# A change to a kernel

A Trainium2 kernel in raw Bass. Each change is traced through the code before it is run; then its result is given, and at the end why.

## The inputs

From the reference program:

~~~python
kernel_name = 'mk_adj_preln_d2_adj_r2_45198a'
_drawn_inputs = setup_inputs
def setup_inputs(seed: int=0):
    np.random.seed(seed)
    _w = jnp.asarray
    def _rec_inputs():
        import jax
        import jax.numpy as jnp
        _gk = jax.random.key(seed)
        x = -0.000929 + 1 * jax.random.normal(jax.random.fold_in(_gk, 1), (4096, 128), jnp.float32)
        _a = jax.random.bernoulli(jax.random.fold_in(_gk, 2), 0.000488281, (4096, 4096))
        _a = jnp.logical_or(_a, jnp.swapaxes(_a, -1, -2))
        _a = jnp.logical_or(_a, jnp.eye(4096, dtype=bool))
        adj = _a.astype(jnp.int32)
        return (x, adj)
    x, adj = _rec_inputs()
    def _L0_gnn_setup():
        import jax, jax.numpy as jnp
        import numpy as np
        from jax import lax
        N = 4096
        D = 128
        CHUNK = 128
        key = jax.random.key(seed)
        k1, k2 = jax.random.split(key)
        x = jax.random.normal(k1, (N, D), dtype=jnp.float32)
        adj = jax.random.randint(k2, (N, N), 0, 2, dtype=jnp.int32)
        return {'x': x, 'adj': adj}
    _L0_gnn_all = _L0_gnn_setup()
    _L0_gnn_in = {k: v for k, v in _L0_gnn_all.items() if k in ()}
    del _L0_gnn_all
    def _L1_gnn_setup():
        import jax, jax.numpy as jnp
        import numpy as np
        N = 6144
        IN_DIM = 128
        OUT_DIM = 128
        LR_SLOPE = 0.01
        NEG_INF = -9e+16
        key = jax.random.key(seed)
        k1, k2, k3, k4 = jax.random.split(key, 4)
        emb_mat = jax.random.normal(k1, (N, IN_DIM), dtype=jnp.float32)
        adj_mat = jax.random.randint(k2, (N, N), 0, 2, dtype=jnp.int32)
        W = jax.random.normal(k3, (OUT_DIM, IN_DIM), dtype=jnp.float32) * (2.0 / (IN_DIM + OUT_DIM)) ** 0.5
        a = jax.random.normal(k4, (2 * OUT_DIM, 1), dtype=jnp.float32) * (2.0 / (2 * OUT_DIM + 1)) ** 0.5
        return {'emb_mat': emb_mat, 'adj_mat': adj_mat, 'W': W, 'a': a}
    _L1_gnn_all = _L1_gnn_setup()
    _L1_gnn_in = {k: v for k, v in _L1_gnn_all.items() if k in ('W', 'a')}
    del _L1_gnn_all
    return {'x': x, 'adj': adj, 'L1_gnn_W': _L1_gnn_in['W'], 'L1_gnn_a': _L1_gnn_in['a']}
def setup_inputs(seed=0):
    import zlib
    import numpy as np
    out = dict(_drawn_inputs(seed))
    spreads = {}
    factors = {}
    for name, (base, spread) in spreads.items():
        noise = np.random.default_rng([zlib.crc32(name.encode()), seed]).standard_normal(out[name].shape)
        drawn = base * np.exp(spread * noise) if base else spread * noise
        out[name] = jnp.asarray(drawn.astype(out[name].dtype))
    for name, factor in factors.items():
        out[name] = (out[name] * factor).astype(out[name].dtype)
    return out
~~~

## The kernel

This version passes the check below. Parts that the changes do not touch are left out, as marked.

~~~python
import concourse.bass as bass
from concourse import mybir
from contextlib import ExitStack
import itertools
F32, I32 = mybir.dt.float32, mybir.dt.int32
BF16, F16 = mybir.dt.bfloat16, mybir.dt.float16
ALU = mybir.AluOpType
ACT = mybir.ActivationFunctionType
AX = mybir.AxisListType.X
P = 128
N = 4096
T = N // P
D = 128
HALF = N // 2
GROUPS = 256
BITS = N // GROUPS
LEVELS = 3
SLOTS = 16
BLOCKS = 5
EDGES = BLOCKS * P
SHARE = BLOCKS - 1
MOST = 4
GBLOCKS = SHARE * MOST + 1
E2 = EDGES + 2
ROWLEN = D + 2
EW = D + 1
NEG_SLOPE = 0.01
EPS = 1e-5
HMAX = 64.0
BIG = 1e30
MASKED = -9e16
PAIRS = T // 2
OFF = 0.375
BASE = OFF * OFF
GROUPED = (1, 1, 2, 2, 2, 2, 2, 2, 1, 1)
GROUP_PAIRS = [list(range(sum(GROUPED[:g]), sum(GROUPED[:g + 1]))) for g in range(len(GROUPED))]
GROUP_OF = [g for g, n in enumerate(GROUPED) for _ in range(n)]
BACK = {2: [0], 3: [1], 15: [12], 16: [13], 17: [14], 18: [15], **{p + 3: [p] for p in range(2, 12)}}
EARLY = 2
SQ = 2
LAST = 22
C_ID, C_TRI, C_ROW1, C_IOTA, C_G = 0, P, 2 * P, 3 * P, 3 * P + EDGES
C_PB = C_G + GROUPS
C_S = C_PB + BLOCKS * MOST
C_P1 = C_S + SLOTS
C_SHIFT = C_P1 + 1
C_TRI2 = C_SHIFT + P
C_E0 = C_TRI2 + P
C_DW = C_E0 + 1
C_DC = C_DW + P
DIAGW = GROUPS + T - 1
C_BASE = C_DC + DIAGW
CONSTS = C_BASE + MOST
# ... lines 54 to 75 left out
    def __init__(self, eng, sem):
        self.eng, self.sem, self.n, self.seen = eng, sem, 0, 0
        eng.sem_inc(sem)
        eng.sem_clear(sem)
    def did(self, ins):
        ins.then_inc(self.sem, 1)
        self.n += 1
        return self.n
    def need(self, n):
        if self.seen < n:
            self.eng.wait_ge(self.sem, n)
            self.seen = n
    def then(self, ins):
        self.need(self.did(ins))
    def wait(self):
        self.need(self.n)
def build(nc, x, adj, W, a, consts, out, h_rows, e_rows):
    ctx = ExitStack()
    with ctx:
        def sb(name, shape, dt=F32):
            return ctx.enter_context(nc.sbuf_tensor(name, shape, dt))
        def ps(name, cols):
            return ctx.enter_context(nc.psum_tensor(name, [P, cols], F32))
        def sem(name):
            return ctx.enter_context(nc.semaphore(name))
        cst = sb("cst", [P, CONSTS])
        ident = cst[:, C_ID:C_ID + P]
# ... lines 103 to 115 left out
        cut_w = sb("cut_w", [P, 2, P], F16)
        adj_in = sb("adj_in", [P, 2, N], I32)
        mask = sb("mask", [P, 2, 2, N], BF16)
        X = sb("X", [P, T, D])
        H = sb("H", [P, T, D])
        EN = sb("EN", [P, T, D + 2])
        G = sb("G", [P, 2, GBLOCKS, EW])
# ... lines 123 to 152 left out
        V = sb("V", [P, T, 20], F16)
        NV = sb("NV", [P, MOST, 20], F16)
        ge_s = sb("ge_s", [P, MOST, E2], F16)
        kpos = sb("kpos", [P, MOST * BLOCKS])
        onehot = sb("onehot", [P, MOST * BLOCKS, SLOTS])
        pick = sb("pick", [P, MOST * BLOCKS, SLOTS])
        lastm = sb("lastm", [P, MOST * BLOCKS])
        cut = sb("cut", [P, 2 * MOST, EDGES], BF16)
        scan = sb("scan", [P, EDGES])
        scanT = sb("scanT", [P, 2, BLOCKS, P])
        S = sb("S", [P, 2, 2, BLOCKS, P])
        agg = sb("agg", [P, 2, D])
        h1p = sb("h1p", [P, 2, D])
        h1Tp = sb("h1Tp", [P, 2, P])
        h1, h1T = h1p[:, 0, :], h1Tp[:, 0, :]
        WX = sb("WX", [P, D + 2])
        Wsb = sb("Wsb", [P, D])
        asb = sb("asb", [P, 2])
        work = adj_in[:, :, :].rearrange("p q n -> p (q n)").bitcast(F32)
        G_last = work[:, 0:(2 * SHARE + 1) * EW].rearrange("p (b d) -> p b d", d=EW)
        work = work[:, 0:12 * EDGES].rearrange("p (k q e) -> p k q e", k=6, q=2)
        z, exp_pos, exp_neg, prob = (work[:, k] for k in range(4))
        probT = work[:, 4].rearrange("p q (b d) -> p q b d", b=BLOCKS)
        outside = work[:, 5]
        mid = sb("mid", [P, T])
        reach = sb("reach", [P, T])
        zmax = sb("zmax", [P, 1])
# ... lines 180 to 188 left out
        O = sb("O", [P, 2, D])
# ... lines 190 to 198 left out
        e_wide = adj_in[:, 1, :].bitcast(F32)
        t_all = H[:, :, :].rearrange("p t d -> p (t d)")
        by_tile = lambda buf, t: buf.rearrange("p (r t) -> p t r", t=T)[:, bass.ds(t, 1), :].rearrange("p a r -> p (a r)")
        aggT = h1T
        front_ps = ps("front_ps", 1024)
        key_ps = front_ps[:, 0:512]
        emb_ps = front_ps[:, 512:1024]
        list_ps = ps("list_ps", 512)
        gt_ps = ps("gt_ps", 1024)
        back_ps = ps("back_ps", 1024)
        seg_ps = ps("seg_ps", 512)
        LB = list_ps[:, 8:8 + 20 * BLOCKS * MOST].rearrange("p (b v) -> p b v", v=20)
        above_ps = list_ps[:, 8 + 20 * BLOCKS * MOST:8 + 20 * (BLOCKS + 1) * MOST].rearrange("p (u v) -> p u v", v=20)
        tb_ps = [back_ps, front_ps]
        seg2 = seg_ps[:, 0:2 * D].rearrange("p (u d) -> p u d", u=2)
        cst_in, x_in, w_in = sem("cst_in"), [sem(f"x_in{c}") for c in range(4)], sem("w_in")
# ... lines 215 to 219 left out
        counted, start_made, spans_made = sem("counted"), sem("start_made"), sem("spans_made")
        lists_made, lists_taken = sem("lists_made"), sem("lists_taken")
        idx_ready = sem("idx_ready")
        cut_made, cut_saved = sem("cut_made"), sem("cut_saved")
        gathered = [[sem(f"gathered{q}_{b}") for b in range(GBLOCKS)] for q in range(2)]
        gt_made, scanned = sem("gt_made"), sem("scanned")
        back_made, back_saved = sem("back_made"), sem("back_saved")
        ends_made, seg_made, seg_taken = sem("ends_made"), sem("seg_made"), sem("seg_taken")
        x1_stats, std1_made, rstd1_made, h1_made, h1T_made, h1T_saved = (sem("x1_stats"), sem("std1_made"), sem("rstd1_made"), sem("h1_made"), sem("h1T_made"), sem("h1T_saved"))
        emb_made, emb_saved, emb_stored = sem("emb_made"), sem("emb_saved"), [sem("emb_stored0"), sem("emb_stored1")]
        std0_made = sem("std0_made")
        stats0, h0_made, h0_made2, h0_stored = sem("stats0"), sem("h0_made"), sem("h0_made2"), sem("h0_stored")
        wx_ps_made, wx_saved = sem("wx_ps_made"), sem("wx_saved")
# ... lines 233 to 241 left out
        def settled(eng, who):
            eng.sem_inc(passed[who])
# ... lines 244 to 260 left out
        def wait(eng, s, value):
            if isinstance(value, int) and value <= 0:
                return
            eng.wait_ge(s, value)
        def span(g):
            return GROUP_PAIRS[g][0] * 2, len(GROUP_PAIRS[g]) * 2
        def closes(s):
            return next((g for g, pairs in enumerate(GROUP_PAIRS) if pairs[-1] == s), None)
        def back(s):
            return BACK.get(s, [])
        def place(t):
            g = GROUP_OF[t // 2]
            return g, t - span(g)[0]
        def rows(g, half):
            return G_last if half == 0 and g == len(GROUPED) - 1 else G[:, g % 2, :, :]
        def landed(g, b, half):
            use = lambda k, n: sum(1 for f in range(k) if f % 2 == g % 2 and b <= SHARE * span(f)[1])
            return 16 * (use(g + 1, 0) + (use(len(GROUPED), 0) if half else 0))
        def pair(buf, i, cols=slice(None)):
            return buf[:, bass.ds(i * 2, 2), cols] if len(buf.shape) == 3 else buf[:, bass.ds(i * 2, 2)]
        XC = 4
        TC = T // XC
        def flag(eng):
            eng.wait_ge(flag_made, 1)
            return eng.value_load(general[0:1, 0:1], min_val=0, max_val=1 << 20)
        def tile(buf, t, cols=slice(None)):
            return buf[:, bass.ds(t, 1), cols].rearrange("p a d -> p (a d)")
        @block.sync
        def _(sp):
# ... lines 290 to 296 left out
            def load_half(i, u, h):
                t = i * 2 + u
                wait(sp, signed, (t - 2) * 2 + h + 1)
                sp.dma_start(adj_in[:, u, h * HALF:(h + 1) * HALF],
                             tile(adj_v, t, slice(h * HALF, (h + 1) * HALF))).then_inc(adj_loaded[u][h], 16)
            def load(i):
                for u in range(2):
                    for h in range(2):
                        load_half(i, u, h)
# ... lines 306 to 313 left out
            def step(s):
                if s + 2 < PAIRS:
                    load(s + 2)
                if s == PAIRS - 2:
                    with nc.allow_non_contiguous_dma(reason="diagonal"):
                        sp.dma_start(diag[:, :], diag_v).then_inc(diag_in, 16)
                for e in back(s - 3):
                    sp.wait_ge(emb_saved, e + 1)
                    sp.dma_start(pair(e_v, e), pair(EN, e)).then_inc(emb_stored[e % 2], 16)
            for s in range(LAST):
# ... lines 324 to 343 left out
        def _(pool):
            pool.wait_ge(h0_stored, 16 * XC)
            def gather(table, width, half, g, blocks):
                for b in blocks:
                    k = (b // SHARE) * BLOCKS + b % SHARE if b < SHARE * span(g)[1] else span(g)[1] * BLOCKS - 1
                    pool.indirect_dma_start(out=rows(g, half)[:, b, 0:width], out_offset=None, in_=table,
                                            in_offset=bass.IndirectOffsetOnAxis(ap=idx[:, g, k:k + 1], axis=0)).then_inc(gathered[g % 2][b], 16)
            def fetch(table, width, half, g, freed):
                t0, n = span(g)
                for u in range(n):
                    if g >= 2:
                        old, m = span(g - 2)
                        pool.wait_ge(freed, old + min(u + (u == n - 1), m - 1) + 1)
                    settled(pool, "pool")
                    gather(table, width, half, g, range(SHARE * u, SHARE * (u + 1) + (u == n - 1)))
# ... lines 359 to 363 left out
            for q in range(2):
                pool.wait_ge(emb_stored[q], 16 * PAIRS // 2)
            for g in range(len(GROUPED)):
                fetch(e_rows, EW, 1, g, num_made)
        @block.scalar
        def _(act):
            def square(i, u, h):
                t = i * 2 + u
                act.wait_ge(adj_loaded[u][h], i * 16 + 16)
                wait(act, keys_made, t - 3)
                act.activation(mask[:, i % 2, u, h * HALF:(h + 1) * HALF], adj_in[:, u, h * HALF:(h + 1) * HALF], ACT.Square,
                               bias=minus_off[:, :], accum_out=tile(deg, t, slice(h, h + 1))).then_inc(signed, 1)
            def inverse(c):
                ts = slice(c * TC, (c + 1) * TC)
                act.wait_ge(stats0, c + 1)
                act.activation(std[:, ts], mv[:, ts, 1], ACT.Sqrt, bias=eps[:, :]).then_inc(std0_made, 1)
# ... lines 380 to 390 left out
            act.wait_ge(wx_ps_made, 1)
            act.activation(WX[:, :], emb_ps[:, 0:D + 2], ACT.Copy).then_inc(wx_saved, 1)
            for i in range(1, SQ):
                for u in range(2):
                    for h in range(2):
                        square(i, u, h)
            def save_scan(p, u):
                act.wait_ge(back_made, p * 2 + u + 1)
                wait(act, seg_made, p * 2 + u - 1)
                act.activation(scanT[:, u, :, :].rearrange("p b d -> p (b d)"), back_ps[:, 0:EDGES], ACT.Copy).then_inc(back_saved, 1)
            def save_cut(t):
                act.wait_ge(cut_made, t + 1)
                wait(act, scanned, t - 2 * MOST + 1)
                act.activation(cut[:, t % (2 * MOST), :], back_ps[:, 0:EDGES], ACT.Copy).then_inc(cut_saved, 1)
            def normalise(r):
                act.wait_ge(x1_stats, r + 1)
                act.activation(pair(std, r), mv1[:, :, 1], ACT.Sqrt, bias=eps[:, :]).then_inc(std1_made, 1)
                wait(act, h1T_made, r)
                for u in range(2):
                    ins = act.activation(h1p[:, u, :], tile(X, r * 2 + u), ACT.Relu, bias=nmr[:, bass.ds(r * 2 + u, 1)])
                ins.then_inc(h1_made, 1)
            def save_turned(e):
                act.wait_ge(h1T_made, e + 1)
                act.activation(h1Tp[:, :, :].rearrange("p u d -> p (u d)"), emb_ps[:, 0:2 * P], ACT.Copy).then_inc(h1T_saved, 1)
            def save_emb(e):
                act.wait_ge(emb_made, e + 1)
                act.wait_ge(rstd1_made, e + 1)
                for u in range(2):
                    ins = act.activation(tile(EN, e * 2 + u), emb_ps[:, u * (D + 2):(u + 1) * (D + 2)], ACT.Copy,
                                         scale=rstd[:, bass.ds(e * 2 + u, 1)])
                ins.then_inc(emb_saved, 1)
            def step(s):
                def squares(halves, when):
                    if when and s + SQ < PAIRS:
                        for u, h in halves:
                            square(s + SQ, u, h)
                late = s < EARLY
                ps, rs, es = back(s), back(s - 1), back(s - 2)
                cuts = range(*(lambda t0, n: (t0, t0 + n))(*span(closes(s)))) if closes(s) is not None else ()
                squares(((0, 0), (0, 1)), not late)
                if ps:
                    save_scan(ps[0], 0)
                if es:
                    save_turned(es[0])
                squares(((1, 0),), not late)
                if ps:
                    save_scan(ps[0], 1)
                squares(((1, 1),), not late)
                for p in ps[1:]:
                    save_scan(p, 0)
                    save_scan(p, 1)
                if rs:
                    normalise(rs[0])
                squares(((0, 0), (0, 1)), late)
                for t in cuts[:1]:
                    save_cut(t)
                if es:
                    save_emb(es[0])
                for t in cuts[1:]:
                    save_cut(t)
                squares(((1, 0), (1, 1)), late)
                for e in es[1:]:
                    save_turned(e)
                    save_emb(e)
                for r in rs[1:]:
                    normalise(r)
            for s in range(LAST):
                step(s)
            def mark_outside(t, u):
                if isinstance(t, int) and t >= T:
                    return
                wait(act, z_made, t - 1)
                act.activation(outside[:, u, :], iota_e[:, :], ACT.Square, bias=mid[:, bass.ds(t, 1)]).then_inc(c_out, 1)
                act.wait_ge(c_out, t + 1)
                act.activation(outside[:, u, :], outside[:, u, :], ACT.Relu, bias=reach[:, bass.ds(t, 1)], scale=BIG).then_inc(outside_made, 1)
            def tile1(t, u):
                if not isinstance(t, int) or t >= 1:
                    act.wait_ge(probT_made, t)
                    wait(act, num_made, t - 2)
                    act.activation(probT[:, 1 - u, :, :].rearrange("p b d -> p (b d)"), gt_ps[:, 0:EDGES], ACT.Copy).then_inc(probT_saved, 1)
                if not isinstance(t, int) or t < T:
                    act.wait_ge(m_made, t + 1)
                    wait(act, probs_made, t - 1)
# ... lines 474 to 484 left out
            with act.If(flag(act) > 0):
                with act.Fori(0, T) as t:
# ... lines 487 to 489 left out
                    act.wait_ge(gh1T_ps, t + 1)
                    act.activation(h1T, emb_ps[:, 0:P], ACT.Copy).then_inc(gh1T_saved, 1)
                with act.Fori(0, T) as t:
                    act.wait_ge(gmax1_made, t + 1)
                    act.activation(e_wide, e_wide, ACT.Exp, bias=neg_max[:, 0:1], accum_out=den[:, 0:1]).then_inc(gprob_made, 1)
        @block.vector
        def _(dve):
            def means(link, t):
                at = t % 4
                done = [link.did(dve.bn_stats(stat6[:, at + u, :], X[:, t + u, :])) for u in range(2)]
                for u in range(2):
                    link.need(done[u])
                    link.did(dve.bn_aggr(mv[:, t + u, :], stat6[:, at + u, :]))
            def scales(c):
                ts = slice(c * TC, (c + 1) * TC)
                dve.wait_ge(std0_made, c + 1)
                link.then(dve.reciprocal(rstd[:, ts], std[:, ts]))
                link.did(dve.scalar_tensor_tensor(nmr[:, ts], mv[:, ts, 0], -1.0, rstd[:, ts], ALU.mult, ALU.mult))
                link.wait()
                dve.sem_inc(scales0)
            def relu_norm(c):
                for t in range(c * TC, (c + 1) * TC):
                    link.did(dve.tensor_scalar(H[:, t, :], X[:, t, :], rstd[:, t:t + 1], nmr[:, t:t + 1], ALU.mult, ALU.add))
                link.wait()
                piece = H[:, c * TC:(c + 1) * TC, :].rearrange("p t d -> p (t d)")
                dve.tensor_scalar(piece, piece, 0.0, None, ALU.max).then_inc(h0_made2, 1)
            dve.memset(minus_off[:, :], -OFF)
            dve.memset(eps[:, :], EPS)
# ... lines 518 to 527 left out
            for k in range(BITS):
                dve.tensor_scalar(code_w[:, k, :], ident, float(2 ** (k + 10)), None, ALU.mult)
            dve.tensor_copy(key_row[:, :], cst[:, C_G:C_G + GROUPS])
            dve.tensor_copy(diag_w[:, :], cst[:, C_DW:C_DW + P])
            dve.tensor_copy(diag_c[:, :], cst[:, C_DC:C_DC + DIAGW])
            dve.memset(ones_b[:, :], 1.0).then_inc(cst_made, 1)
            dve.wait_ge(cst_made, 1)
            scales(XC - 1)
            def scan_max(p, u):
                t = p * 2 + u
                dve.wait_ge(gt_made, t + 1)
                dve.wait_ge(cut_saved, t + 1)
                wait(dve, back_made, t)
                dve.tensor_tensor_scan(scan[:, :], cut[:, t % (2 * MOST), :], gt_ps[:, 0:EDGES], 0.0, ALU.add, ALU.max).then_inc(scanned, 1)
            def row_ends(p, u, part):
                lo, hi = ((0, 3), (3, BLOCKS))[part]
                last = last_row[:, bass.ds(p * 2 + u, 1), lo:hi].rearrange("p a b -> p b a").broadcast_to([P, hi - lo, P])
                dve.wait_ge(lists_taken, GROUP_OF[p] + 1)
                wait(dve, seg_made, (p - 1) * 2)
                dve.tensor_tensor(S[:, p % 2, u, lo:hi, :], row1.rearrange("p (a r) -> p a r", a=1).broadcast_to([P, hi - lo, P]),
                                  last, ALU.is_equal).then_inc(ends_made, 1)
            def inverse_std(i):
                dve.wait_ge(std1_made, i + 1)
                dve.reciprocal(pair(rstd, i), pair(std, i)).then_inc(rstd1_made, 1)
            def residual(r):
                dve.wait_ge(seg_made, r * 2 + 2)
                dve.tensor_tensor(agg[:, :, :], seg2, pair(H, r), ALU.max).then_inc(seg_taken, 1)
                yield
                wait(dve, std1_made, r)
                dve.wait_ge(seg_taken, r + 1)
                link = Chain(dve, c_seg)
                link.did(dve.tensor_tensor(pair(X, r), pair(X, r), agg[:, :, :], ALU.add))
                yield
                link.wait()
                for u in range(2):
                    link.did(dve.bn_stats(stat6[:, u, :], tile(X, r * 2 + u)))
                    yield
                for u in range(2):
                    link.need(2 + u)
                    link.did(dve.bn_aggr(mv1[:, u, :], stat6[:, u, :]))
                    yield
                link.wait()
                dve.tensor_scalar(pair(nmr, r), mv1[:, :, 0], -1.0, None, ALU.mult).then_inc(x1_stats, 1)
                yield
            def read_keys(s):
                ps, es = back(s), back(s - 2)
                more = itertools.chain(*(residual(r) for r in back(s - 1)))
                go = lambda: next(more, None)
                g = closes(s)
                if s < PAIRS:
                    at = (s - GROUP_PAIRS[GROUP_OF[s]][0]) * 2
                    dve.wait_ge(keys_made, s * 2 + 2)
                    link = Chain(dve, c_keys)
                    keys = [key_ps[:, u * GROUPS:(u + 1) * GROUPS] for u in range(2)]
                    m = [link.did(dve.max(top[:, at + u, 0:8], keys[u])) for u in range(2)]
                    for u in range(2):
                        link.need(m[u])
                        m[u] = link.did(dve.match_replace(keys2[:, u, :], top[:, at + u, 0:8], keys[u], -1.0))
                    link.need(m[0])
                    link.did(dve.max(top[:, at, 8:16], keys2[:, 0, :]))
                    link.need(m[1])
                    dve.sem_inc(keys_taken)
                    m = link.did(dve.max(top[:, at + 1, 8:16], keys2[:, 1, :]))
                if ps:
                    scan_max(ps[0], 0)
                if g is not None:
                    t0, n = span(g)
                    w = n * SLOTS
                    take = slice(t0, t0 + n)
# ... lines 597 to 628 left out
                    for u in range(n):
                        link.need(m[u])
                        m[u] = link.did(dve.max(val[:, u, 8:16], cand2[:, u, :]))
                    go()
                    link.wait()
# ... lines 634 to 637 left out
                    with nc.allow_low_precision(reason="a count up to 16"):
                        link.did(dve.tensor_reduce(V[:, take, 18], valid[:, 0:n, :], AX, ALU.add))
                    link.wait()
                    dve.sem_inc(counted)
                for _ in more:
                    pass
                for e in es:
                    inverse_std(e)
                if ps:
                    scan_max(ps[0], 1)
                for p in ps[1:]:
                    for u in range(2):
                        scan_max(p, u)
            def spans(g):
                t0, n = span(g)
                take = slice(t0, t0 + n)
                dve.wait_ge(start_made, g + 1)
                wait(dve, cut_made, t0)
                link = Chain(dve, c_span)
                a = link.did(dve.tensor_tensor_scan(begin[:, 1:n], list_ps[:, 4:4 + n - 1], base[:, 1:n], 0.0, ALU.add, ALU.max))
                link.did(dve.tensor_copy(NV[:, 0:n, 0:19], above_ps[:, 0:n, 0:19]))
                link.need(a)
                a = link.did(dve.tensor_tensor(carry[:, 0:n], begin[:, 0:n], base[:, 0:n], ALU.subtract))
                link.need(a)
                b = link.did(dve.tensor_tensor(start[:, take], list_ps[:, 0:n], carry[:, 0:n], ALU.add))
                link.did(dve.scalar_tensor_tensor(V[:, take, 16], carry[:, 0:n], first_row, list_ps[:, 0:n], ALU.mult, ALU.add))
                link.need(b)
                for u in range(n):
                    ins = dve.tensor_scalar(ge_s[:, u, 2:E2], iota_e[:, :], start[:, t0 + u:t0 + u + 1], None, ALU.is_ge)
                    if u < n - 1:
                        link.did(ins)
                link.wait()
                ins.then_inc(spans_made, 1)
            def lists(s):
                g = closes(s)
                ends = iter([(p, u, part) for p in back(s + 1)[:1] for u in range(2) for part in range(2)])
                def fill():
                    for p, u, part in itertools.islice(ends, 1):
                        row_ends(p, u, part)
                fill()
                if g is not None:
# ... lines 679 to 701 left out
                    link.wait()
                    dve.tensor_scalar(idx[:, g, at], flat(red_all), float(N // 2), float(N - 1), ALU.add, ALU.min).then_inc(idx_ready, 1)
                for p, u, part in ends:
                    row_ends(p, u, part)
# ... lines 706 to 720 left out
            def step(s):
                for p in back(s)[1:]:
                    for u in range(2):
                        for part in range(2):
                            row_ends(p, u, part)
                read_keys(s)
                if closes(s) is not None:
                    spans(closes(s))
                lists(s)
# ... lines 730 to 750 left out
            dve.tensor_reduce(bad_row[:, :], bad[:, :, :].rearrange("p c t -> p (c t)"), AX, ALU.add).then_inc(checked, 1)
            dve.wait_ge(emb_saved, PAIRS)
            tgt, src = EN[:, :, D], EN[:, :, D + 1]
            link = Chain(dve, c_set)
            link.did(dve.tensor_scalar(src01[:, :], src, NEG_SLOPE, None, ALU.mult))
            link.then(dve.tensor_tensor(junk[:, 0:T], tgt, src, ALU.add))
            dve.scalar_tensor_tensor(xself[:, :], junk[:, 0:T], NEG_SLOPE, junk[:, 0:T], ALU.mult, ALU.max).then_inc(self_made, 1)
            def tile1(t, u):
                has = not isinstance(t, int)
# ... lines 760 to 805 left out
            dve.wait_ge(bad_summed, 1)
            dve.tensor_copy(general[:, :], list_ps[:, 0:1]).then_inc(flag_made, 1)
            for t in range(T + 2):
                tile1(t, t % 2)
# ... lines 810 to 875 left out
        def _(pe):
# ... lines 877 to 879 left out
            pe.matmul(emb_ps[:, D:D + 1], Wsb[:, :], asb[:, 1:2], start=True, stop=True)
            pe.matmul(emb_ps[:, D + 1:D + 2], Wsb[:, :], asb[:, 0:1], start=True, stop=True).then_inc(wx_ps_made, 1)
            def codes(i, u):
                pe.wait_ge(signed, i * 4 + u * 2 + 2)
                if u == 0:
                    wait(pe, keys_taken, i)
                keys = key_ps[:, u * GROUPS:(u + 1) * GROUPS]
                pe.matmul(keys, ones_b[:, :], key_row[:, :], start=True, stop=False)
                for k in range(BITS):
                    pe.matmul(keys, code_w[:, k, :], mask[:, i % 2, u, k * GROUPS:(k + 1) * GROUPS], start=False, stop=False)
                first = T - 1 - (i * 2 + u)
                pe.matmul(keys, diag_w[:, :], diag_c[:, first:first + GROUPS], start=False, stop=True).then_inc(keys_made, 1)
            codes(0, 0)
            codes(0, 1)
            def turn_gathered(p, u):
                t = p * 2 + u
                g, v = place(t)
                wait(pe, scanned, t)
                for b in range(BLOCKS):
                    pe.wait_ge(gathered[g % 2][v * SHARE + b], landed(g, v * SHARE + b, 0))
                    ins = pe.transpose(gt_ps[:, b * P:(b + 1) * P], rows(g, 0)[:, v * SHARE + b, 0:D], ident)
                ins.then_inc(gt_made, 1)
            def turn_back(i, u):
                pe.wait_ge(scanned, i * 2 + u + 1)
                for b in range(BLOCKS):
                    ins = pe.transpose(back_ps[:, b * P:(b + 1) * P], scan[:, b * P:(b + 1) * P], ident)
                ins.then_inc(back_made, 1)
            def pick_ends(p, u):
                pe.wait_ge(back_saved, p * 2 + u + 1)
                pe.wait_ge(ends_made, p * 4 + u * 2 + 2)
                if u == 0:
                    wait(pe, seg_taken, p)
                for b in range(BLOCKS):
                    ins = pe.matmul(seg_ps[:, u * D:(u + 1) * D], S[:, p % 2, u, b, :], scanT[:, u, b, :], start=(b == 0), stop=(b == BLOCKS - 1))
                ins.then_inc(seg_made, 1)
            def cuts(g):
                t0, n = span(g)
                for u in range(n):
                    wait(pe, cut_saved, t0 + u)
                    if u == 0:
                        wait(pe, back_saved, 2 * sum(len(back(s)) for s in range(GROUP_PAIRS[g][-1] + 1)))
                    for lo, hi in ((0, 512), (512, EDGES)):
                        pe.matmul(back_ps[:, lo:hi], cut_w[:, 0, :], ge_s[:, u, lo + 2:hi + 2], start=True, stop=False)
                        ins = pe.matmul(back_ps[:, lo:hi], cut_w[:, 1, :], ge_s[:, u, lo + 1:hi + 1], start=False, stop=True)
                    ins.then_inc(cut_made, 1)
            def turn_h1(e):
                pe.wait_ge(h1_made, e + 1)
                if e == 0:
                    pe.wait_ge(wx_saved, 1)
                wait(pe, emb_saved, e)
                for u in range(2):
                    ins = pe.transpose(emb_ps[:, u * P:(u + 1) * P], h1p[:, u, :], ident)
                ins.then_inc(h1T_made, 1)
            def embed(e):
                pe.wait_ge(h1T_saved, e + 1)
                for u in range(2):
                    ins = pe.matmul(emb_ps[:, u * (D + 2):(u + 1) * (D + 2)], h1Tp[:, u, :], WX[:, :], start=True, stop=True)
                ins.then_inc(emb_made, 1)
            def starts(g):
                t0, n = span(g)
                pe.wait_ge(counted, g + 1)
                wait(pe, lists_taken, g)
                cnt_h = V[:, t0:t0 + n, 18]
                pe.matmul(list_ps[:, 0:n], tri[:, :], cnt_h, start=True, stop=True)
                pe.matmul(list_ps[:, 4:4 + n], ones_h[:, :], cnt_h, start=True, stop=True)
                pe.matmul(above_ps[:, 0:n, :], shift_w[:, 0, :], V[:, t0:t0 + n, :], start=True, stop=True)
                pe.matmul(above_ps[:, 0:n, 16], shift_w[:, 1, :], cnt_h, start=True, stop=True).then_inc(start_made, 1)
            def fill_lists(g):
                t0, n = span(g)
                pe.wait_ge(spans_made, g + 1)
                for u in range(n):
                    for b in range(BLOCKS):
                        at = 8 + 20 * (u * BLOCKS + b)
                        edges = slice(2 + b * P, 2 + (b + 1) * P)
                        pe.matmul(list_ps[:, at:at + 19], ge_s[:, u, edges], V[:, t0 + u, 0:19], start=True, stop=False)
                        ins = pe.matmul(list_ps[:, at:at + 19], ge_s[:, u, edges], NV[:, u, 0:19], start=False, stop=True)
                ins.then_inc(lists_made, 1)
            def step(s):
                ps, es, g = back(s), back(s - 2), closes(s)
                more = s + 1 < PAIRS
                if ps:
                    turn_gathered(ps[0], 0)
                if more and s >= EARLY:
                    codes(s + 1, 0)
                if ps:
                    pe.wait_ge(cut_saved, min(T, sum(span(f)[1] for f in range(len(GROUPED)) if GROUP_PAIRS[f][-1] < s)))
                    turn_back(ps[0], 0)
                if es:
                    turn_h1(es[0])
                if ps:
                    turn_gathered(ps[0], 1)
                if more and s >= EARLY:
                    codes(s + 1, 1)
                if es:
                    embed(es[0])
                if g is not None:
                    starts(g)
                if ps:
                    pick_ends(ps[0], 0)
                    turn_back(ps[0], 1)
                if g is not None:
                    fill_lists(g)
                if ps:
                    pick_ends(ps[0], 1)
                for p in ps[1:]:
                    for u in range(2):
                        turn_gathered(p, u)
                        turn_back(p, u)
                        pick_ends(p, u)
                if more and s < EARLY:
                    codes(s + 1, 0)
                    codes(s + 1, 1)
                if g is not None:
                    cuts(g)
                for e in es[1:]:
                    turn_h1(e)
                    embed(e)
            for s in range(LAST):
                step(s)
            pe.wait_ge(checked, 1)
            pe.matmul(list_ps[:, 0:1], ones[:, :], bad_row[:, :], start=True, stop=True).then_inc(bad_summed, 1)
            def targets(t):
                g, v = place(t)
                wait(pe, z_made, t - 1)
                for b in range(BLOCKS):
                    pe.wait_ge(gathered[g % 2][v * SHARE + b], landed(g, v * SHARE + b, 1))
                    ins = pe.matmul(tb_ps[t % 2][:, b * P:(b + 1) * P], rows(g, 1)[:, v * SHARE + b, D:D + 1].broadcast_to([P, P]), ident, start=True, stop=True)
                ins.then_inc(tb_made, 1)
            def turn_prob(t, u):
                pe.wait_ge(probs_made, t + 1)
                wait(pe, probT_saved, t)
                for b in range(BLOCKS):
                    ins = pe.transpose(gt_ps[:, b * P:(b + 1) * P], prob[:, u, b * P:(b + 1) * P], ident)
                ins.then_inc(probT_made, 1)
            def product(t):
                g, v = place(t)
                pe.wait_ge(probT_saved, t + 1)
                wait(pe, num_taken, t)
                for b in range(BLOCKS):
                    ins = pe.matmul(seg_ps[:, 0:D], probT[:, t % 2, b, :], rows(g, 1)[:, v * SHARE + b, 0:D], start=(b == 0), stop=(b == BLOCKS - 1))
                ins.then_inc(num_made, 1)
# ... lines 1021 to 1030 left out
            with pe.If(flag(pe) > 0):
                with pe.Fori(0, T) as t:
                    pe.wait_ge(gh_ready, t + 1)
                    pe.transpose(emb_ps[:, 0:P], h1, ident).then_inc(ghT_ps, 1)
                with pe.Fori(0, T) as t:
                    pe.wait_ge(gmax_made, t + 1)
                    pe.transpose(seg_ps[:, 0:D], aggT, ident).then_inc(gagg_made, 1)
                with pe.Fori(0, T) as t:
                    pe.wait_ge(gh1_made, t + 1)
                    pe.transpose(emb_ps[:, 0:P], h1, ident).then_inc(gh1T_ps, 1)
                    pe.wait_ge(gh1T_saved, t + 1)
                    pe.matmul(emb_ps[:, P:P + D + 2], h1T, WX[:, :], start=True, stop=True).then_inc(gemb_ps, 1)
                    pe.wait_ge(gt_ready, t + 1)
                    pe.matmul(seg_ps[:, 0:P], zmax[:, 0:1].broadcast_to([P, P]), ident, start=True, stop=True).then_inc(gt_ps_made, 1)
                with pe.Fori(0, T) as t:
                    def product(j, first, last):
                        pe.wait_ge(gprob_ready, t * T + j + 1)
                        pe.transpose(emb_ps[:, 0:P], h1, ident).then_inc(gprobT_ps, 1)
                        pe.wait_ge(gprobT_saved, t * T + j + 1)
                        ins = pe.matmul(seg_ps[:, 0:D], h1T, tile(EN, j, slice(0, D)), start=first, stop=last)
                        if last:
                            ins.then_inc(gnum_made, 1)
# ... lines 1053 to 1056 left out
def kernel(**inputs):
# ... lines 1058 to 1065 left out
    for name, value in given.items():
        a = _np.ascontiguousarray(value)
        arrays[f"in_{name}_dram"] = a
        args.append(nc.dram_tensor(f"in_{name}_dram", a.shape, _mybir.dt.from_np(a.dtype), kind="ExternalInput").ap())
    args.append(nc.dram_tensor("out_0_dram", (N, D), _mybir.dt.float32, kind="ExternalOutput").ap())
    args.append(nc.dram_tensor("h_rows", (N, D), _mybir.dt.float32, kind="Internal").ap())
    args.append(nc.dram_tensor("e_rows", (N, ROWLEN), _mybir.dt.float32, kind="Internal").ap())
# ... lines 1073 to 1076 left out
~~~

## The check

Each version is built for the chip and then run in the instruction-level simulator with its race detector on. The run must end, and the outputs must be finite and agree with the reference within bounds. A version can fail by a data race, a semaphore race, a deadlock, NaN or inf, wrong values, a read of memory that it has not written, or a refusal by the build. The simulator fills memory that was never written with NaN and refuses most reads of bytes that still belong to an earlier tile. The race detector takes semaphore waits and drains, with what follows from them, as order. Queue order serves between TensorE's matmuls and transposes, except in the row-tile case below; on another engine it does not order a compute instruction's write after an earlier compute instruction's read, whatever the distance. It also counts as data races, when nothing orders them, two engines on one PSUM bank and 32-partition quadrant, reads included; two matmuls from different row tiles of one tiling mode into one bank and quadrant; and two Pool instructions in which different Q7 cores both read or both write the same 16 partitions, the cores being counted from each operand's start partition. A wait on an engine's compute instruction covers its earlier compute instructions. Most reads of SBUF or PSUM bytes last written under another tensor's name are refused, padding included.

## Change 1, to the kernel above

~~~diff
--- before.py
+++ after.py
@@ -158,7 +158,7 @@
         pick = sb("pick", [P, MOST * BLOCKS, SLOTS])
         lastm = sb("lastm", [P, MOST * BLOCKS])
         cut = sb("cut", [P, 2 * MOST, EDGES], BF16)
-        scan = sb("scan", [P, EDGES])
+        scan = sb("scan", [P, 2, EDGES])
         scanT = sb("scanT", [P, 2, BLOCKS, P])
         S = sb("S", [P, 2, 2, BLOCKS, P])
         agg = sb("agg", [P, 2, D])
@@ -202,8 +202,9 @@
         aggT = h1T
         front_ps = ps("front_ps", 1024)
         key_ps = front_ps[:, 0:512]
-        emb_ps = front_ps[:, 512:1024]
+        cut_ps = front_ps[:, 512:1024]
         list_ps = ps("list_ps", 512)
+        emb_ps = list_ps
         gt_ps = ps("gt_ps", 1024)
         back_ps = ps("back_ps", 1024)
         seg_ps = ps("seg_ps", 512)
@@ -268,6 +269,20 @@
             return next((g for g, pairs in enumerate(GROUP_PAIRS) if pairs[-1] == s), None)
         def back(s):
             return BACK.get(s, [])
+        def cut_at(s, mid):
+            last = lambda k: next((g for g, pairs in enumerate(GROUP_PAIRS) if pairs[-1] == s - k), None)
+            g, before, two = last(0), last(1), last(2)
+            if not mid and g is not None:
+                return g, (span(g)[0],)
+            tiles = ()
+            if mid and two is not None and span(two)[1] == MOST:
+                tiles = (span(two)[0] + 3,)
+            if before is not None:
+                t0, n = span(before)
+                tiles += (t0 + 1,) if mid else (t0 + 2,) if n == MOST else ()
+            return None, tiles
+        def cuts_to(t):
+            return t + 1 + GROUP_OF[t // 2] + 1
         def place(t):
             g = GROUP_OF[t // 2]
             return g, t - span(g)[0]
@@ -398,10 +413,18 @@
                 act.wait_ge(back_made, p * 2 + u + 1)
                 wait(act, seg_made, p * 2 + u - 1)
                 act.activation(scanT[:, u, :, :].rearrange("p b d -> p (b d)"), back_ps[:, 0:EDGES], ACT.Copy).then_inc(back_saved, 1)
-            def save_cut(t):
-                act.wait_ge(cut_made, t + 1)
-                wait(act, scanned, t - 2 * MOST + 1)
-                act.activation(cut[:, t % (2 * MOST), :], back_ps[:, 0:EDGES], ACT.Copy).then_inc(cut_saved, 1)
+            def save_cut(which):
+                g, tiles = which
+                if g is not None:
+                    t0, n = span(g)
+                    at = t0 % (2 * MOST)
+                    act.wait_ge(cut_made, t0 + g + 1)
+                    wait(act, scanned, t0 + n - 2 * MOST)
+                    act.activation(cut[:, at:at + n, SHARE * P:EDGES], cut_ps[:, 0:n * P].rearrange("p (u e) -> p u e", u=n), ACT.Copy).then_inc(cut_saved, 1)
+                for t in tiles:
+                    act.wait_ge(cut_made, cuts_to(t))
+                    wait(act, scanned, t - 2 * MOST + 1)
+                    act.activation(cut[:, t % (2 * MOST), 0:SHARE * P], cut_ps[:, :], ACT.Copy).then_inc(cut_saved, 1)
             def normalise(r):
                 act.wait_ge(x1_stats, r + 1)
                 act.activation(pair(std, r), mv1[:, :, 1], ACT.Sqrt, bias=eps[:, :]).then_inc(std1_made, 1)
@@ -426,34 +449,24 @@
                             square(s + SQ, u, h)
                 late = s < EARLY
                 ps, rs, es = back(s), back(s - 1), back(s - 2)
-                cuts = range(*(lambda t0, n: (t0, t0 + n))(*span(closes(s)))) if closes(s) is not None else ()
-                squares(((0, 0), (0, 1)), not late)
+                squares(((0, 0),), not late)
+                if es:
+                    save_turned(es[0])
+                squares(((0, 1),), not late)
+                if es:
+                    save_emb(es[0])
                 if ps:
                     save_scan(ps[0], 0)
-                if es:
-                    save_turned(es[0])
+                save_cut(cut_at(s, True))
                 squares(((1, 0),), not late)
                 if ps:
                     save_scan(ps[0], 1)
                 squares(((1, 1),), not late)
-                for p in ps[1:]:
-                    save_scan(p, 0)
-                    save_scan(p, 1)
                 if rs:
                     normalise(rs[0])
                 squares(((0, 0), (0, 1)), late)
-                for t in cuts[:1]:
-                    save_cut(t)
-                if es:
-                    save_emb(es[0])
-                for t in cuts[1:]:
-                    save_cut(t)
+                save_cut(cut_at(s, False))
                 squares(((1, 0), (1, 1)), late)
-                for e in es[1:]:
-                    save_turned(e)
-                    save_emb(e)
-                for r in rs[1:]:
-                    normalise(r)
             for s in range(LAST):
                 step(s)
             def mark_outside(t, u):
@@ -536,9 +549,9 @@
             def scan_max(p, u):
                 t = p * 2 + u
                 dve.wait_ge(gt_made, t + 1)
-                dve.wait_ge(cut_saved, t + 1)
-                wait(dve, back_made, t)
-                dve.tensor_tensor_scan(scan[:, :], cut[:, t % (2 * MOST), :], gt_ps[:, 0:EDGES], 0.0, ALU.add, ALU.max).then_inc(scanned, 1)
+                dve.wait_ge(cut_saved, cuts_to(t))
+                wait(dve, back_made, t - 1)
+                dve.tensor_tensor_scan(scan[:, t % 2, :], cut[:, t % (2 * MOST), :], gt_ps[:, 0:EDGES], 0.0, ALU.add, ALU.max).then_inc(scanned, 1)
             def row_ends(p, u, part):
                 lo, hi = ((0, 3), (3, BLOCKS))[part]
                 last = last_row[:, bass.ds(p * 2 + u, 1), lo:hi].rearrange("p a b -> p b a").broadcast_to([P, hi - lo, P])
@@ -574,6 +587,8 @@
                 more = itertools.chain(*(residual(r) for r in back(s - 1)))
                 go = lambda: next(more, None)
                 g = closes(s)
+                for e in es:
+                    inverse_std(e)
                 if s < PAIRS:
                     at = (s - GROUP_PAIRS[GROUP_OF[s]][0]) * 2
                     dve.wait_ge(keys_made, s * 2 + 2)
@@ -641,8 +656,6 @@
                     dve.sem_inc(counted)
                 for _ in more:
                     pass
-                for e in es:
-                    inverse_std(e)
                 if ps:
                     scan_max(ps[0], 1)
                 for p in ps[1:]:
@@ -652,7 +665,7 @@
                 t0, n = span(g)
                 take = slice(t0, t0 + n)
                 dve.wait_ge(start_made, g + 1)
-                wait(dve, cut_made, t0)
+                wait(dve, cut_made, t0 + g)
                 link = Chain(dve, c_span)
                 a = link.did(dve.tensor_tensor_scan(begin[:, 1:n], list_ps[:, 4:4 + n - 1], base[:, 1:n], 0.0, ALU.add, ALU.max))
                 link.did(dve.tensor_copy(NV[:, 0:n, 0:19], above_ps[:, 0:n, 0:19]))
@@ -900,9 +913,10 @@
                     ins = pe.transpose(gt_ps[:, b * P:(b + 1) * P], rows(g, 0)[:, v * SHARE + b, 0:D], ident)
                 ins.then_inc(gt_made, 1)
             def turn_back(i, u):
-                pe.wait_ge(scanned, i * 2 + u + 1)
+                t = i * 2 + u
+                pe.wait_ge(scanned, t + 1)
                 for b in range(BLOCKS):
-                    ins = pe.transpose(back_ps[:, b * P:(b + 1) * P], scan[:, b * P:(b + 1) * P], ident)
+                    ins = pe.transpose(back_ps[:, b * P:(b + 1) * P], scan[:, t % 2, b * P:(b + 1) * P], ident)
                 ins.then_inc(back_made, 1)
             def pick_ends(p, u):
                 pe.wait_ge(back_saved, p * 2 + u + 1)
@@ -912,21 +926,24 @@
                 for b in range(BLOCKS):
                     ins = pe.matmul(seg_ps[:, u * D:(u + 1) * D], S[:, p % 2, u, b, :], scanT[:, u, b, :], start=(b == 0), stop=(b == BLOCKS - 1))
                 ins.then_inc(seg_made, 1)
-            def cuts(g):
-                t0, n = span(g)
-                for u in range(n):
-                    wait(pe, cut_saved, t0 + u)
-                    if u == 0:
-                        wait(pe, back_saved, 2 * sum(len(back(s)) for s in range(GROUP_PAIRS[g][-1] + 1)))
-                    for lo, hi in ((0, 512), (512, EDGES)):
-                        pe.matmul(back_ps[:, lo:hi], cut_w[:, 0, :], ge_s[:, u, lo + 2:hi + 2], start=True, stop=False)
-                        ins = pe.matmul(back_ps[:, lo:hi], cut_w[:, 1, :], ge_s[:, u, lo + 1:hi + 1], start=False, stop=True)
+            def cut_masks(which):
+                def mask_edges(out, v, lo, hi):
+                    pe.matmul(out, cut_w[:, 0, :], ge_s[:, v, lo + 2:hi + 2], start=True, stop=False)
+                    return pe.matmul(out, cut_w[:, 1, :], ge_s[:, v, lo + 1:hi + 1], start=False, stop=True)
+                g, tiles = which
+                if g is not None:
+                    t0, n = span(g)
+                    wait(pe, cut_saved, t0 + g)
+                    for v in range(n):
+                        ins = mask_edges(cut_ps[:, v * P:(v + 1) * P], v, SHARE * P, EDGES)
                     ins.then_inc(cut_made, 1)
-            def turn_h1(e):
+                for t in tiles:
+                    pe.wait_ge(cut_saved, cuts_to(t) - 1)
+                    mask_edges(cut_ps[:, :], place(t)[1], 0, SHARE * P).then_inc(cut_made, 1)
+            def turn_h1(e, taken):
                 pe.wait_ge(h1_made, e + 1)
-                if e == 0:
-                    pe.wait_ge(wx_saved, 1)
                 wait(pe, emb_saved, e)
+                wait(pe, lists_taken, taken)
                 for u in range(2):
                     ins = pe.transpose(emb_ps[:, u * P:(u + 1) * P], h1p[:, u, :], ident)
                 ins.then_inc(h1T_made, 1)
@@ -935,10 +952,13 @@
                 for u in range(2):
                     ins = pe.matmul(emb_ps[:, u * (D + 2):(u + 1) * (D + 2)], h1Tp[:, u, :], WX[:, :], start=True, stop=True)
                 ins.then_inc(emb_made, 1)
-            def starts(g):
+            def starts(g, embedded):
                 t0, n = span(g)
                 pe.wait_ge(counted, g + 1)
                 wait(pe, lists_taken, g)
+                wait(pe, emb_saved, embedded)
+                if g == 0:
+                    pe.wait_ge(wx_saved, 1)
                 cnt_h = V[:, t0:t0 + n, 18]
                 pe.matmul(list_ps[:, 0:n], tri[:, :], cnt_h, start=True, stop=True)
                 pe.matmul(list_ps[:, 4:4 + n], ones_h[:, :], cnt_h, start=True, stop=True)
@@ -956,44 +976,37 @@
                 ins.then_inc(lists_made, 1)
             def step(s):
                 ps, es, g = back(s), back(s - 2), closes(s)
+                after = back(s + 1)
                 more = s + 1 < PAIRS
-                if ps:
-                    turn_gathered(ps[0], 0)
+                if es:
+                    turn_h1(es[0], sum(1 for f in range(s) if closes(f) is not None))
                 if more and s >= EARLY:
                     codes(s + 1, 0)
+                if es:
+                    embed(es[0])
                 if ps:
-                    pe.wait_ge(cut_saved, min(T, sum(span(f)[1] for f in range(len(GROUPED)) if GROUP_PAIRS[f][-1] < s)))
                     turn_back(ps[0], 0)
-                if es:
-                    turn_h1(es[0])
-                if ps:
                     turn_gathered(ps[0], 1)
+                cut_masks(cut_at(s, True))
                 if more and s >= EARLY:
                     codes(s + 1, 1)
-                if es:
-                    embed(es[0])
                 if g is not None:
-                    starts(g)
+                    starts(g, sum(len(back(f - 2)) for f in range(s + 1)))
                 if ps:
                     pick_ends(ps[0], 0)
                     turn_back(ps[0], 1)
+                if after and ps and g is None:
+                    turn_gathered(after[0], 0)
                 if g is not None:
                     fill_lists(g)
                 if ps:
                     pick_ends(ps[0], 1)
-                for p in ps[1:]:
-                    for u in range(2):
-                        turn_gathered(p, u)
-                        turn_back(p, u)
-                        pick_ends(p, u)
                 if more and s < EARLY:
                     codes(s + 1, 0)
                     codes(s + 1, 1)
-                if g is not None:
-                    cuts(g)
-                for e in es[1:]:
-                    turn_h1(e)
-                    embed(e)
+                cut_masks(cut_at(s, False))
+                if after and (g is not None or not ps):
+                    turn_gathered(after[0], 0)
             for s in range(LAST):
                 step(s)
             pe.wait_ge(checked, 1)
~~~

### Trace

1. The hunks in order.
 - `scan` becomes `[P, 2, EDGES]`, 2560 bytes more per partition.
 - `emb_ps` moves from bank 1 of `front_ps` to the `list_ps` bank; `cut_ps` takes bank 1 of `front_ps`.
 - `cut_at(s, mid)` and `cuts_to(t)` are added: which cut work runs in step s, and its count in `cut_made`/`cut_saved`.
 - ACT `save_cut` now has one tail instruction per group (columns 512:640) and one per tile (0:512), both from `cut_ps`.
 - ACT `step` is reordered: embedding saves come first, cuts at two points, and the `ps[1:]`, `es[1:]`, `rs[1:]` loops are gone.
 - DVE `scan_max` uses `scan[:, t % 2]` and waits `cuts_to(t)` and `back_made` t-1; `inverse_std` moves to the head of `read_keys`; `spans` waits `cut_made` at `t0 + g`.
 - PE `turn_back` reads the two-slot scan; `cuts` becomes `cut_masks`; `turn_h1` waits `lists_taken`; `starts` waits `emb_saved` and `wx_saved`; `step` is reordered and gathers ahead.

2. Scan slots. The scan of tile t overwrites the slot of tile t-2. `wait(dve, back_made, t - 1)` means tiles 0..t-2 have been transposed. Tile 2 waits 1, so tile 0 has been read. In the other direction `pe.wait_ge(scanned, t + 1)` precedes the transpose. Both directions close.

3. `back_ps` without cuts. `turn_back(p, 1)` follows `pick_ends(p, 0)`, which waits `back_saved` 2p+1. The next pair's `turn_back(., 0)` follows `pick_ends(p, 1)`. ACT has finished reading each time. Every `BACK` list has one entry, so the deleted `[1:]` loops did nothing.

4. Early gather. `turn_gathered(after[0], 0)` writes `gt_ps` after `wait(pe, scanned, t)`. At s=1, `after` is [0] and group 1 closes, so it is issued last. At s=2 (`g` None) it follows `turn_back(0, 1)`, which already waited scanned 2. At s=3 `back(4)` is empty; at s=4 `ps` is empty and `after` is [2], so pair 2 is turned at the end. Each pair is turned exactly once before its scan.

5. Shared `list_ps` bank inside the steps. `turn_h1(e, taken)` waits `lists_taken` for every group closed before s, so DVE's list reads are over. `embed` waits `h1T_saved`. `starts` waits `emb_saved` for all embeddings through step s, and for g=0 it waits `wx_saved`. Columns 0:260 are rewritten only after ACT has read them. The increment of `lists_taken` is in lines left out, but the old `starts` relied on it in the same way.

6. The same bank after the steps. `embed(15)` is issued at s=20, since `back(18)` is [15]. PE then waits only `checked` and writes `list_ps[:, 0:1]`. On DVE, `checked` comes before `dve.wait_ge(emb_saved, PAIRS)`, so no printed line orders ACT's `save_emb(15)` read before that matmul. Lines 730 to 750 are left out. This is a likely data race, provided the kernel gets that far.

7. Counts of the cut protocol. Each group contributes 1 tail and n tiles. Groups before g contribute t0 tiles and g tails, so `t0 + g` is the total before group g. Tile t is then number t + 1 + (g + 1), which is `cuts_to(t)`. The numbering holds if every tile is emitted in order.

8. First trips of `cut_at`. Groups close at s = 0, 1, 3, 5, 7, 9, 11, 13, 14, 15.
 - s=0 end: tail 0 and tile 0, count 2.
 - s=1 mid: tile 1, count 3. End: tail 1 and tile 2, count 5.
 - s=2 mid: tile 3, count 6.
 - s=3 end: tail 2 and tile 4, count 8. `spans(2)` wanted 4+2=6, which was met.
 - s=4 mid: tile 5. End: tile 6 (`n == MOST`), count 10.
 - s=5 mid: `two` is group 2, tile 7, count 11. `spans(3)` wants 8+3=11, met. End: tail 3 and tile 8.
 The pattern works while a four-tile group is followed by a step that closes nothing.

9. Middle trips. Groups 3 to 6 repeat this. At s=13 mid, `two` is group 6 (closed at 11), tile 23, bringing the count to 24+7=31. At s=13 end, tail 7 and tile 24 bring it to 33 = `cuts_to(24)`.

10. Does step 14 still emit tile 26? Group 7 holds pairs 12 and 13, tiles 24..27, and group 8 is pair 14 alone, closing at s=14. Mid: `before` is 7, giving tile 25, count 34. `two` looks for a group ending at pair 12 and finds none. End: `if not mid and g is not None: return g, (span(g)[0],)` returns (8, (28,)) at once, so the branch giving `t0 + 2` for `before` is never reached. Tile 26 is emitted nowhere. Tile 27 comes only at s=15 mid, along with 29.

11. Following the counts at s=14. DVE `spans(8)` does `wait(dve, cut_made, t0 + g)`, 28+8=36. PE has issued 34 increments by the mid point of step 14. After that PE issues `starts(8, ...)`, then `fill_lists(8)`, which does `pe.wait_ge(spans_made, 9)`. `spans_made` 9 is the last instruction of `spans(8)`, behind the wait for 36. Every further `cut_made` increment is behind `fill_lists(8)` on PE's queue. PE waits for DVE and DVE waits for PE. Even past that, the tail of group 8 would wait `cut_saved` 36 with only 34 saved.

12. Can anything else supply the two missing increments? `cut_made` is incremented only by `cut_masks` among the printed PE lines. ACT asks `cut_at` the same question and so skips tile 26 as well; at s=14 end it waits `cut_made` 28+8+1=37. ACT stops too.

13. Is an earlier fault met first? The tail save writes `cut[:, at:at + n, 512:640]` after `scanned` >= t0+n-8, which frees all n slots. The tile save waits t-7, which frees its own slot. `at + n` stays within 8 for four-tile groups (at = 4 or 0) and for pairs. `cut_ps` sits in bank 1 and `key_ps` in bank 0, so DVE key reads do not meet ACT cut reads. PE rewrites `cut_ps` only after `cut_saved` covers all earlier saves. `ge_s` is rewritten only after `cut_made` covers all earlier groups. Tail matmuls stay within 512 columns. The `scan` growth is small. Nothing fails before step 14.

14. Weighing. The cycle in step 11 holds on every schedule: constants 36 against 34, fixed by `GROUPED`. The race of step 6 lies beyond step 21 and is never executed. The forecast is that PE and DVE stop at step 14, with ACT behind them, reported as a deadlock.

Verdict before the run: it deadlocks (chance of passing: 3 in 100).

### Result

The version deadlocked.

~~~text
DeadlockException: Deadlock detected!
simulate(): machine quiescent with 40 timeline(s) still parked — deadlock:
  core 0 I-1822: parked on SemWait { wait: SyncWait { sync_type: semaphore, id: 121, ant_name: Some("cut_made"), wait_mode: sem_ge_imm, wait_value: Some(37), wait_reg: None }, receive_overhead_ns: 4 }
  core 0 I-214: parked on SemWait { wait: SyncWait { sync_type: semaphore, id: 171, ant_name: Some("emb_saved"), wait_mode: sem_ge_imm, wait_value: Some(11), wait_reg: None }, receive_overhead_ns: 0 }
  core 0 I-3919: parked on SemWait { wait: SyncWait { sync_type: semaphore, id: 121, ant_name: Some("cut_made"), wait_mode: sem_ge_imm, wait_value: Some(36), wait_reg: None }, receive_overhead_ns: 11 }
  core 0 I-7175: parked on SemWait { wait: SyncWait { sync_type: semaphore, id: 117, ant_name: Some("spans_made"), wait_mode: sem_ge_imm, wait_value: Some(9), wait_reg: None }, receive_overhead_ns: 29 }
~~~

## Trying a fix

Steps 10 to 12 found it: `cut_made` 36 is `spans(8)`, 37 is `save_cut` of tail 8, `spans_made` 9 is `fill_lists(8)`; `emb_saved` 11 follows. Tiles 26 and 27 must move to step 14's mid point, without repeating 27 at step 15. Step 6's likely race is mended too.

~~~diff
--- before.py
+++ after.py
@@ -276,9 +276,9 @@
                 return g, (span(g)[0],)
             tiles = ()
-            if mid and two is not None and span(two)[1] == MOST:
+            if mid and two is not None and before is None and span(two)[1] == MOST:
                 tiles = (span(two)[0] + 3,)
             if before is not None:
                 t0, n = span(before)
-                tiles += (t0 + 1,) if mid else (t0 + 2,) if n == MOST else ()
+                tiles += tuple(range(t0 + 1, t0 + n)) if mid and g is not None else (t0 + 1,) if mid else (t0 + 2,) if n == MOST else ()
             return None, tiles
         def cuts_to(t):
@@ -1011,4 +1011,5 @@
                 step(s)
             pe.wait_ge(checked, 1)
+            pe.wait_ge(emb_saved, PAIRS)
             pe.matmul(list_ps[:, 0:1], ones[:, :], bad_row[:, :], start=True, stop=True).then_inc(bad_summed, 1)
             def targets(t):
~~~

Step 14 now issues tiles 25, 26 and 27 before `starts(8)`, so `cut_made` reaches 36; tail 8 and tile 28 make 38, tile 29 makes 39 for `spans(9)`, and tile 31 ends at 42. Their saves need at most `scanned` 20, already reached by then. The added `emb_saved` wait depends on no later PE work. The remaining risk is a bank conflict in the shared `list_ps` bank or in left-out lines, never reached before. Chance of passing: 87 in 100.

The patched version passed the check.

The run confirms that the `cut_at` edits end the deadlock; it was not run on a chip. They cure the fault: all three remaining tiles of group 7 precede `starts(8)`. Tile 26 did not move, since change 1 issued it nowhere: the patch adds it. Given up is the later place of tile 27, which change 1 had put at step 15's mid point. The `emb_saved` wait answers a race only likely, since it rests on left-out lines around `checked`; no run tested that hunk alone, so its need is unproven.

## Why change 1 failed

The deciding rule comes from the code: a wait for a fixed count ends only if enough increments can come before it, and here the increment of tile 26 was issued nowhere, while every later one, that of tile 27 included, stood behind `fill_lists(8)` on PE's queue. The Trainium skill's page on debugging hangs lists unsatisfiable semaphore waits as a cause of hangs, so a chip would hang too (not run). Before the change, `cuts(g)` made the masks of every tile of a group in the step that closed it, so the size of the next group did not matter.

The trace in hindsight. Steps 10 and 11 decided it, and the message and the passing run bear them out. Step 5 rested on the left-out increment of `lists_taken`, and step 6 on left-out lines around `checked`. The first run stopped before the place that step 6 names. The patched version adds `pe.wait_ge(emb_saved, PAIRS)` there and passes, which does not show whether the race would have been reported without it. In the kernel before the change, the separate banks of `emb_ps` and `list_ps` protected that place.

To carry over. When work from one group is spread over later pipeline steps behind cumulative semaphore counts, list every tile emitted where the group size changes, here a four-tile group followed by a one-pair group, and compare the running count with each fixed wait.
